# A change to a kernel

A Trainium2 kernel in raw Bass. Each change is traced through the code before it is run; then its result is given, and at the end why.

## The inputs

The reference program's inputs, by name, type and shape:

~~~text
x: float32 [16, 512, 128]
adj: float32 [512, 512]
L0_gnn_alpha_train: float32 [512]
L0_gnn_w: float32 [128, 128]
L0_gnn_d: float32 [128]
L0_gnn_fc_in_w: float32 [128, 128]
L0_gnn_fc_in_b: float32 [128]
L1_gnn_W_lin: float32 [128, 128]
L1_gnn_W_val: float32 [128, 128]
L1_gnn_a: float32 [4, 32]
L1_gnn_W_out: float32 [128, 128]
L1_gnn_src: int32 [256]
L1_gnn_dst: int32 [256]
~~~

## The kernel

This version passes the check below. Parts that the changes do not touch are left out, as marked.

~~~python
from contextlib import ExitStack
from math import comb
import concourse.bass as bass
from concourse import mybir
ALU = mybir.AluOpType
ACT = mybir.ActivationFunctionType
AX_X = mybir.AxisListType.X
F32 = mybir.dt.float32
F32R = mybir.dt.float32r
BF16 = mybir.dt.bfloat16
I32 = mybir.dt.int32
U32 = mybir.dt.uint32
P = 128
STEPS = 8
DT = 1.0 / STEPS
POW = 3
LN_EPS = 1e-5
LOG_EPS = 1e-8
SLOPE = 0.2
FAR = -1e30
LEAST = -3e38
def gnn_two_layers(nc, x, adj, alpha, w, d, fc_w, fc_b, W_lin, W_val, a, W_out, src, dst, out):
    B, N, D = x.shape
    E = src.shape[0]
    HEADS, DH = a.shape
    NT = N // P
    ET = E // P
    GB = 4
    NG = B // GB
    W = GB * D
    GH = GB * HEADS
    BLOCKS = (STEPS + POW) // POW
    assert D == P and N == NT * P and E == 2 * P and NT == 4 and BLOCKS == 3 and W == 512
    with ExitStack() as ctx:
        def sb(name, shape, dt=F32, where=ctx):
            return where.enter_context(nc.sbuf_tensor(name, shape, dt))
        def sem(name):
            return ctx.enter_context(nc.semaphore(name))
        X = sb("X", [P, NG, GB, NT, D])
        MT = [sb(f"MT{j}_{k}", [P, NT, N], F32R) for j in (1, 2, 3) for k in ("hi", "lo")]
        M1h, M1l, M2h, M2l, M3h, M3l = MT
        Zh = sb("Zh", [P, POW, BLOCKS * D], F32R)
        Zl = sb("Zl", [P, POW, BLOCKS * D], F32R)
        TB = sb("TB", [P, NT, D])
        gat = sb("gat", [P, NT, 2 * E], F32R)
        scat = sb("scat", [P, ET, N], F32R)
# ... lines 47 to 50 left out
        apad = sb("apad", [P, GB, GH])
        lgrow = sb("lgrow", [GH, E])
        far = sb("far", [GH, E + 1], BF16)
        same = sb("same", [GH, E + 1], BF16)
        mean1 = sb("mean1", [P, NG * GB * NT])
        rstd1 = sb("rstd1", [P, NG * GB * NT])
        stats = sb("stats", [P, GB * NT, 6])
        lnw = sb("lnw", [P, 6, GB * NT])
# ... lines 59 to 67 left out
        selr = sb("selr", [GH, GB, P], F32R)
        atth = sb("atth", [GH, E], F32R)
        attl = sb("attl", [GH, E], F32R)
        sm = [sb(f"sm{i}", [GH, E]) for i in range(3)]
        with ExitStack() as before:
            lr = sb("lr", [P, 2 * E], F32, before)
            lrt = sb("lrt", [P, 2 * E], F32, before)
        avh = sb("avh", [P, 2, E], F32R)
        avl = sb("avl", [P, 2, E], F32R)
        with ExitStack() as early:
            A = sb("A", [P, NT, N], F32, early)
# ... lines 79 to 101 left out
        B1 = sb("B1", [P, NT, W])
        Ch = sb("Ch", [P, NT, W], F32R)
        Cl = sb("Cl", [P, NT, W], F32R)
        Gh = sb("Gh", [P, 2, 2 * E], F32R)
        Gl = sb("Gl", [P, 2, 2 * E], F32R)
# ... lines 107 to 114 left out
        norm2 = sb("norm2", [P, 2, GB * NT])
# ... lines 116 to 128 left out
        bank = [ctx.enter_context(nc.psum_tensor(f"bank{i}", [P, 512], F32)) for i in range(8)]
        PV, PZ, PA, PL = bank[0:2], bank[2:4], bank[4:6], bank[6:8]
        VB = PV + PA[1:2]
# ... lines 132 to 139 left out
            """.split()
        S = type("Semaphores", (), {n: sem(n) for n in names})
        ld_adj = [sem(f"ld_adj{h}") for h in range(2)]
        x_loaded = [sem(f"x_loaded{g}") for g in range(NG)]
        x_d = x.rearrange("(g b) (p t) d -> g p b t d", b=GB, t=NT)
        out_d = out.rearrange("(g b) (p t) d -> g p b t d", b=GB, t=NT)
        def xg(g, b=None, t=None):
            v = X[:, bass.ds(g, 1), :, :, :]
            if t is None:
                return v[:, :, b, :, :].rearrange("p o t d -> p (o t) d")
            if b is None:
                return v[:, :, :, t, :].rearrange("p o b d -> p (o b) d")
            return v[:, :, b, t, :].rearrange("p o d -> p (o d)")
        def ht(t):
            return (lrt if t % 2 else lr)[:, :]
        def gather_bank(b, last):
            return (PL + PV if last else PL + PL)[b][:, :]
        def gathered(p, last):
            if last:
                return B2h[:, 2 * p:2 * p + 2, :], B2l[:, 2 * p:2 * p + 2, :]
            return Gh[:, :, :], Gl[:, :, :]
        def weighted(p):
            return (Gh[:, 0, :], Gl[:, 0, :]) if p else (
                avh[:, :, :].rearrange("p b e -> p (b e)"), avl[:, :, :].rearrange("p b e -> p (b e)"))
        def leaked(p, last):
            return B1[:, 0, :] if last and p else lr[:, :]
        def sloped(p, last):
            return B1[:, 1, :] if last and p else lrt[:, :]
        def project_banks(p, last):
            return PV if last and p else PL
        def part(t):
            return slice(t * P, (t + 1) * P)
        block = ctx.enter_context(nc.Block())
        @block.sync
        def _(sp):
            for t in range(0, NT, 2):
                sp.dma_start(A[:, t:t + 2, :], adj.rearrange("(p t) m -> p t m", t=NT)[:, t:t + 2, :]).then_inc(ld_adj[t // 2], 16)
            sp.wait_ge(S.ld_alpha, 16)
            sp.dma_start(X[:, 0, :, :, :], x_d[0]).then_inc(x_loaded[0], 16)
            for i, m in enumerate((W_lin, W_val, W_out)):
                sp.dma_start(wraw[:, 1 + i, :], m).then_inc(S.ld_l1, 16)
            sp.dma_start(small[:, 5:6], a.rearrange("h (e o) -> (h e) o", o=1)).then_inc(S.ld_a, 16)
            for g in range(1, NG):
                sp.dma_start(X[:, g, :, :, :], x_d[g]).then_inc(x_loaded[g], 16)
            for i, e in enumerate((src, dst)):
                sp.dma_start(irow[:, i, :], e.partition_broadcast(P)).then_inc(S.ld_idx, 16)
                sp.dma_start(icol[:, i, :], e.rearrange("(p t) -> p t", t=ET)).then_inc(S.ld_idx, 16)
            with sp.Fori(0, NG - 1) as g:
                sp.wait_ge(S.s_out, g * NT + NT)
                sp.dma_start(out_d[bass.ds(g, 1)].rearrange("o p b t d -> (o p) b t d"),
                             X[:, bass.ds(g, 1), :, :, :].rearrange("p o b t d -> p (o b) t d")).then_inc(S.stored, 16)
            for t in range(NT):
                sp.wait_ge(S.s_out, (NG - 1) * NT + t + 1)
                sp.dma_start(out_d[NG - 1][:, :, t, :], X[:, NG - 1, :, t, :]).then_inc(S.stored, 16)
            sp.wait_ge(S.stored, 16 * (NG - 1 + NT))
        @block.gpsimd
        def _(pool):
            exact = dict(allow_small_or_imprecise_dtypes=True)
# ... lines 198 to 230 left out
            def body(g, last):
                x0_norm(g, 2)
                x0_norm(g, 3)
                if not last:
                    x0_norm(g + 1, 0)
                add_bias(g)
                if not last:
                    x0_norm(g + 1, 1)
# ... lines 239 to 244 left out
        def _(pe):
            def product(o, ah, al, bh, bl, start, stop):
                pe.matmul(o, ah, bh, start=start, stop=False)
                pe.matmul(o, ah, bl, start=False, stop=False)
                return pe.matmul(o, al, bh, start=False, stop=stop)
# ... lines 250 to 381 left out
            def cube(g, t, stage):
# ... lines 383 to 394 left out
                for m in range(NT):
                    if t == 0 and stage == 1:
                        pe.wait_ge(S.z_lo, g * (GB * NT) + ((GB - 1) * NT + m + 1))
                    elif t == 0:
                        pe.wait_ge(S.c_lo, g * NT + (m + 1))
                    mm = product(PA[t % 2][:, :], M3h[:, m, part(t)], M3l[:, m, part(t)], bh[:, m, :], bl[:, m, :],
                                 m == 0, m == NT - 1)
                mm.then_inc(S.a1_mm if stage == 1 else S.a2_mm, 1)
            def gather(g, b, last=False):
                if b == 2 and not last:
                    pe.wait_ge(S.u_lr, g * 2 + 1)
                elif b == 3 and not last:
                    pe.wait_ge(S.q_cp, g * 2 + 1)
                o = gather_bank(b, last)
                for t in range(NT):
                    if b == 0:
                        pe.wait_ge(S.h_lo, g * NT + (t + 1))
                    pe.matmul(o, Ch[:, t, part(b)], gat[:, t, :], start=(t == 0), stop=False)
                    mm = pe.matmul(o, Cl[:, t, part(b)], gat[:, t, :], start=False, stop=(t == NT - 1))
                mm.then_inc(S.g_mm, 1)
            def project(g, p, last=False):
                pe.wait_ge(S.g_lo, g * GB + (2 * p + 2))
                gh, gl = gathered(p, last)
                ub, qb = project_banks(p, last)
                product(ub[:, :], linh[:, :], linl[:, :], gh[:, :, 0:E], gl[:, :, 0:E], True, True).then_inc(S.u_mm, 1)
                product(qb[:, :], valh[:, :], vall[:, :], gh[:, :, E:2 * E], gl[:, :, E:2 * E], True, True).then_inc(S.q_mm, 1)
            def scores(g, p, last=False):
                pe.wait_ge(S.u_lr, g * 2 + (p + 1))
                if p == 0:
                    pe.wait_ge(S.a2_out, g * NT + NT)
                for b in range(2 * p, 2 * p + 2):
                    mm = pe.matmul(PA[0][0:GH, 0:E], apad[:, b, :], leaked(p, last)[:, (b % 2) * E:(b % 2 + 1) * E],
                                   start=(b == 0), stop=(b == GB - 1))
                mm.then_inc(S.e_mm, 1)
            def spread(g, p, last=False):
                if p == 0:
                    pe.wait_ge(S.attn_ready, g + 1)
                if not last:
                    pe.wait_ge(S.z_lo, (g + 1) * (GB * NT) + (GB * NT - 1 + p))
                for b in range(2 * p, 2 * p + 2):
                    for m in (atth, attl):
                        mm = pe.matmul(PZ[p][:, (b % 2) * E:(b % 2 + 1) * E], selr[:, b, :], m[:, :],
                                       start=(m is atth), stop=(m is attl))
                mm.then_inc(S.bc_mm, 1)
            def project_out(g, p, last=False):
                pe.wait_ge(S.av_lo, g * 2 + (p + 1))
                if p == 0:
                    pe.wait_ge(S.u_lr, g * 2 + 2)
                    pe.wait_ge(S.q_cp, g * 2 + 2)
                vh, vl = weighted(p)
                for t in range(ET):
                    for b in range(2 * p, 2 * p + 2):
                        at = slice((b % 2) * E + t * P, (b % 2) * E + (t + 1) * P)
                        mm = product(PL[t][:, part(b)], vh[:, at], vl[:, at],
                                     outh[:, :], outl[:, :], True, True)
                mm.then_inc(S.y_mm, 1)
            def scatter(g, t):
                if t >= 2:
                    pe.wait_ge(S.s_out, g * NT + (t - 1))
                if t == 1:
                    pe.wait_ge(S.y_lo, g * ET + 2)
                for r in range(ET):
                    if t == 0:
                        pe.wait_ge(S.y_lo, g * ET + (r + 1))
                    pe.matmul(PL[t % 2][:, :], scat[:, r, part(t)], Gh[:, r, :], start=(r == 0), stop=False)
                    mm = pe.matmul(PL[t % 2][:, :], scat[:, r, part(t)], Gl[:, r, :], start=False, stop=(r == ET - 1))
                mm.then_inc(S.s_mm, 1)
            def first_body():
                powers(0, 0)
                powers(0, 1)
                setup_square(3, 0, NT - 1)
# ... lines 466 to 483 left out
            def body(g, last):
# ... lines 485 to 507 left out
                cube(g, 3, 1)
                project_out(l, 0)
                project_out(l, 1)
                for t in range(NT):
                    cube(g, t, 2)
                    if t and not last:
                        scatter(l, t - 1)
                for t in range(0 if last else NT - 1, NT):
                    scatter(l, t)
            setup_features()
            setup_transposes(2, NT)
            setup_square(2, 0, NT)
# ... lines 520 to 522 left out
                body(g, False)
            body(NG - 1, True)
            l = NG - 1
            for b in range(GB):
                gather(l, b, True)
            for p in range(2):
                project(l, p, True)
            for p in range(2):
                scores(l, p, True)
            for p in range(2):
                spread(l, p, True)
            for p in range(2):
                project_out(l, p, True)
            for t in range(NT):
                scatter(l, t)
        @block.scalar
        def _(act):
            def copy(o, i):
                return act.activation(o, i, ACT.Copy)
            def x0_round(g, b):
# ... lines 543 to 547 left out
            def powers(g, b, j0=0, j1=POW):
                n = g * GB + b
                for j in range(j0, j1):
                    act.wait_ge(S.v_mm, g * (GB * POW) + (b * POW + j + 1))
                    if j == 0 and not (type(g) is int and g == 0 and b < 2):
                        act.wait_ge(S.z_mm, n * NT - NT)
                    copy(Vh[:, b % 2, j, :], VB[j][:, :]).then_inc(S.v_hi, 1)
# ... lines 555 to 572 left out
            def second_std(g):
                act.wait_ge(S.ln2_var, g + 1)
                act.activation(lnw[:, 4, :], lnw[:, 3, :], ACT.Sqrt).then_inc(S.ln2_std, 1)
# ... lines 576 to 580 left out
            def gather(g, b, last=False):
                act.wait_ge(S.g_mm, g * GB + (b + 1))
                if b == 2 and not last:
                    act.wait_ge(S.q_mm, g * 2 + 1)
                copy(gathered(b // 2, last)[0][:, b % 2, :], gather_bank(b, last)).then_inc(S.g_hi, 1)
            def project(g, p, last=False):
                act.wait_ge(S.u_mm, g * 2 + (p + 1))
                ub, qb = project_banks(p, last)
                act.activation(sloped(p, last), ub[:, :], ACT.Copy, scale=SLOPE).then_inc(S.u_t, 1)
                act.wait_ge(S.q_mm, g * 2 + (p + 1))
                copy(vv[:, 2 * p:2 * p + 2, :].rearrange("p b e -> p (b e)"), qb[:, :]).then_inc(S.q_cp, 1)
            def exponent(g):
                act.wait_ge(S.e_shift, g + 1)
                act.activation(sm[2][:, :], sm[1][:, :], ACT.Exp).then_inc(S.e_exp, 1)
            def attention_round(g):
                act.wait_ge(S.att_full, g + 1)
                copy(atth[:, :], sm[1][:, :]).then_inc(S.att_hi, 1)
            def weigh(g, p, last=False):
                act.wait_ge(S.av_f, g * 2 + (p + 1))
                copy(weighted(p)[0],
                     vv[:, 2 * p:2 * p + 2, :].rearrange("p b e -> p (b e)")).then_inc(S.av_hi, 1)
            def edge_out(g, t):
                if t == 0:
                    act.wait_ge(S.y_mm, g * 2 + 2)
                copy(Gh[:, t, :], PL[t][:, :]).then_inc(S.y_hi, 1)
            def setup():
                act.dma_start(small[:, 0:NT], alpha.rearrange("(p t) -> p t", t=NT)).then_inc(S.ld_alpha, 16)
                act.dma_start(wraw[:, 0, :], w).then_inc(S.ld_w, 16)
                act.dma_start(small[:, 4:5], d.rearrange("(p o) -> p o", o=1)).then_inc(S.ld_cols, 16)
# ... lines 610 to 697 left out
            def body(g, last):
# ... lines 699 to 735 left out
                    x0_round(g + 1, 1)
                for t in range(ET):
                    edge_out(l, t)
                second_std(g)
            setup()
            first_body()
            with act.Fori(1, NG - 1) as g:
                body(g, False)
            body(NG - 1, True)
            l = NG - 1
            for t in range(NT):
                second_round(l, t)
            for b in range(GB):
                gather(l, b, True)
            for p in range(2):
                project(l, p, True)
            exponent(l)
            attention_round(l)
            for p in range(2):
                weigh(l, p, True)
            for t in range(ET):
                edge_out(l, t)
        @block.vector
        def _(dve):
            def tt(o, x_, y_, op):
                return dve.tensor_tensor(o, x_, y_, op)
            def ts(o, x_, s1, s2, op0, op1=None):
                return dve.tensor_scalar(o, x_, s1, s2, op0, op1) if op1 is not None else dve.tensor_scalar(o, x_, s1, s2, op0)
            def stt(o, x_, s, y_, op0, op1):
                return dve.scalar_tensor_tensor(out=o, in0=x_, scalar=s, in1=y_, op0=op0, op1=op1)
            def low(o, v, hi):
                return tt(o, v, hi.bitcast(F32), ALU.subtract)
            def norm_mean(count, step, var, mean_out):
                st = stats[:, :, :]
                me, ve, mo, vo = st[:, :, 1], st[:, :, 2], st[:, :, 4], st[:, :, 5]
                tt(lnw[:, 0, :], me, mo, ALU.add)
                tt(lnw[:, 1, :], me, mo, ALU.subtract)
                tt(lnw[:, 2, :], ve, vo, ALU.add).then_inc(step, 1)
                dve.wait_ge(step, count + 1)
                tt(lnw[:, 1, :], lnw[:, 1, :], lnw[:, 1, :], ALU.mult)
                ts(mean_out, lnw[:, 0, :], 0.5, None, ALU.mult).then_inc(step, 1)
                dve.wait_ge(step, count + 2)
                stt(lnw[:, 2, :], lnw[:, 1, :], D / 4.0, lnw[:, 2, :], ALU.mult, ALU.add).then_inc(step, 1)
                dve.wait_ge(step, count + 3)
                ts(lnw[:, 3, :], lnw[:, 2, :], 1.0 / D, LN_EPS, ALU.mult, ALU.add).then_inc(var, 1)
            def norm_rstd(g, count, step, std, rstd_out):
                dve.wait_ge(std, g + 1)
                dve.reciprocal(lnw[:, 5, :], lnw[:, 4, :]).then_inc(step, 1)
                dve.wait_ge(step, count + 4)
                tt(lnw[:, 0, :], lnw[:, 5, :], lnw[:, 5, :], ALU.mult).then_inc(step, 1)
                dve.wait_ge(step, count + 5)
                tt(lnw[:, 0, :], lnw[:, 0, :], lnw[:, 3, :], ALU.mult).then_inc(step, 1)
                dve.wait_ge(step, count + 6)
                ts(lnw[:, 0, :], lnw[:, 0, :], -0.5, 1.5, ALU.mult, ALU.add).then_inc(step, 1)
                dve.wait_ge(step, count + 7)
                tt(rstd_out, lnw[:, 5, :], lnw[:, 0, :], ALU.mult).then_inc(step, 1)
                dve.wait_ge(step, count + NORM_STEPS)
            NORM_STEPS = 8
            def first_stats(g, b):
# ... lines 795 to 816 left out
            def x0_low(g, b):
                dve.wait_ge(S.x0_hi, g * GB + (b + 1))
                stt(x0l[:, b % 2, :, :].rearrange("p t d -> p (t d)"), xt[:, :], 0.0,
                    x0h[:, b % 2, :, :].rearrange("p t d -> p (t d)").bitcast(F32), ALU.max, ALU.subtract).then_inc(S.x0_lo, 1)
            def powers(g, b, j0=0, j1=POW):
                for j in range(j0, j1):
                    dve.wait_ge(S.v_hi, g * (GB * POW) + (b * POW + j + 1))
                    low(Vl[:, b % 2, j, :], VB[j][:, :], Vh[:, b % 2, j, :]).then_inc(S.v_lo, 1)
# ... lines 825 to 835 left out
            def first_layer(g, t):
                dve.wait_ge(S.tb_added, g * NT + (t + 1))
                dve.wait_ge(S.a2_mm, g * NT + (t + 1))
                tt(xg(g, None, t), PA[t % 2][:, :].rearrange("p (b d) -> p b d", b=GB), xg(g, None, t), ALU.add).then_inc(S.a2_out, 1)
                dve.wait_ge(S.a2_out, g * NT + (t + 1))
                dve.memset(carrier[:, :], 0.0)
                for b in range(GB):
                    mm = dve.bn_stats(stats[:, b * NT + t, :], xg(g, b, t))
                mm.then_inc(S.ln2_step, 1)
            L2 = NT + NORM_STEPS
            def second_mean(g):
                dve.wait_ge(S.ln2_step, g * L2 + NT)
                norm_mean(g * L2 + NT, S.ln2_step, S.ln2_var, norm2[:, 0, :])
            def second_rstd(g):
                norm_rstd(g, g * L2 + NT, S.ln2_step, S.ln2_std, norm2[:, 1, :])
# ... lines 851 to 858 left out
            def second_low(g, t):
                dve.wait_ge(S.h_hi, g * NT + (t + 1))
                stt(Cl[:, t, :], ht(t), 0.0, Ch[:, t, :].bitcast(F32), ALU.max, ALU.subtract).then_inc(S.h_lo, 1)
            def gather(g, b, last=False):
                dve.wait_ge(S.g_hi, g * GB + (b + 1))
                gh, gl = gathered(b // 2, last)
                low(gl[:, b % 2, :], gather_bank(b, last), gh[:, b % 2, :]).then_inc(S.g_lo, 1)
            def leaky(g, p, last=False):
                dve.wait_ge(S.u_t, g * 2 + (p + 1))
                tt(leaked(p, last), project_banks(p, last)[0][:, :], sloped(p, last), ALU.max).then_inc(S.u_lr, 1)
            SOFT = 7
            def scan(o, mask, v, first, op0, op1):
                return dve.tensor_tensor_scan(o, mask, v, first, op0, op1)
# ... lines 872 to 888 left out
            def softmax_divide(g, half):
                dve.wait_ge(S.soft_step, g * SOFT + 5 + half)
                dve.reciprocal(sm[0][:, half * P:(half + 1) * P], sm[1][:, half * P:(half + 1) * P]).then_inc(S.soft_step, 1)
                if half:
                    dve.wait_ge(S.soft_step, g * SOFT + 7)
                    tt(sm[1][:, :], sm[2][:, :], sm[0][:, :], ALU.mult).then_inc(S.att_full, 1)
            def attention_low(g):
                dve.wait_ge(S.att_hi, g + 1)
                low(attl[:, :], sm[1][:, :], atth[:, :]).then_inc(S.attn_ready, 1)
            def weigh(g, p):
                dve.wait_ge(S.bc_mm, g * 2 + (p + 1))
                v = vv[:, 2 * p:2 * p + 2, :].rearrange("p b e -> p (b e)")
                tt(v, PZ[p][:, :], v, ALU.mult).then_inc(S.av_f, 1)
            def weigh_low(g, p, last=False):
                dve.wait_ge(S.av_hi, g * 2 + (p + 1))
                hi_, lo_ = weighted(p)
                low(lo_, vv[:, 2 * p:2 * p + 2, :].rearrange("p b e -> p (b e)"), hi_).then_inc(S.av_lo, 1)
            def edge_out(g, t):
                dve.wait_ge(S.y_hi, g * ET + (t + 1))
                low(Gl[:, t, :], PL[t][:, :], Gh[:, t, :]).then_inc(S.y_lo, 1)
            def second_layer(g, t):
                dve.wait_ge(S.s_mm, g * NT + (t + 1))
                tt(xg(g, None, t), PL[t % 2][:, :].rearrange("p (b d) -> p b d", b=GB), xg(g, None, t), ALU.add).then_inc(S.s_out, 1)
            def setup():
                dve.wait_ge(S.iota_done, 1)
                ts(ident[:, :], idgrid, 0.0, None, ALU.is_equal).then_inc(S.id_done, 1)
                ts(stack[:, 0, D:2 * D], idgrid, 0.0, None, ALU.is_equal).then_inc(S.r_sb, 1)
                ts(identr[:, :], idgrid, 0.0, None, ALU.is_equal)
                dve.wait_ge(S.sig_done, 1)
                ts(scol_col[:, :], small[:, 16:16 + NT], DT / 2, None, ALU.mult)
                ts(ccol[:, :], small[:, 16:16 + NT], -DT / 2, 1.0 - DT, ALU.mult, ALU.add).then_inc(S.m_step, 1)
                for t in range(NT):
                    if t == 2:
# ... lines 922 to 1164 left out
            def body(g, last):
# ... lines 1166 to 1225 left out
                    x0_low(g + 1, 1)
                for t in range(ET):
                    edge_out(l, t)
                for t in range(NT):
                    first_layer(g, t)
                    if t and not last:
                        second_layer(l, t - 1)
                second_mean(g)
                for t in range(0 if last else NT - 1, NT):
                    second_layer(l, t)
            setup()
            first_body()
            with dve.Fori(1, NG - 1) as g:
                body(g, False)
            body(NG - 1, True)
            l = NG - 1
            second_rstd(l)
            for t in range(NT):
                second_norm(l, t)
                if t:
                    second_low(l, t - 1)
            second_low(l, NT - 1)
            for b in range(GB):
                gather(l, b, True)
            for p in range(2):
                leaky(l, p, True)
            softmax_max(l)
            softmax_shift(l)
            for h in range(2):
                softmax_sum(l, h)
            for h in range(2):
                softmax_divide(l, h)
            attention_low(l)
            for p in range(2):
                weigh(l, p)
            for p in range(2):
                weigh_low(l, p, True)
            for t in range(ET):
                edge_out(l, t)
            for t in range(NT):
                second_layer(l, t)
def kernel(x, adj, L0_gnn_alpha_train, L0_gnn_w, L0_gnn_d, L0_gnn_fc_in_w, L0_gnn_fc_in_b,
           L1_gnn_W_lin, L1_gnn_W_val, L1_gnn_a, L1_gnn_W_out, L1_gnn_src, L1_gnn_dst):
    import numpy as np
# ... lines 1270 to 1276 left out
    for name, value in given.items():
        v = np.ascontiguousarray(value)
        arrays[f"in_{name}"] = v
        args.append(nc.dram_tensor(f"in_{name}", v.shape, mybir.dt.from_np(v.dtype), kind="ExternalInput").ap())
    out = nc.dram_tensor("out", arrays["in_x"].shape, F32, kind="ExternalOutput").ap()
# ... lines 1282 to 1284 left out
~~~

## The check

Each version is built for the chip and then run in the instruction-level simulator with its race detector on. The run must end, and the outputs must be finite and agree with the reference within bounds. A version can fail by a data race, a semaphore race, a deadlock, NaN or inf, wrong values, a read of memory that it has not written, or a refusal by the build. The simulator fills memory that was never written with NaN and refuses most reads of bytes that still belong to an earlier tile.

## Change 1, to the kernel above

~~~diff
--- before.py
+++ after.py
@@ -140,6 +140,10 @@
             """.split()
         S = type("Semaphores", (), {n: sem(n) for n in names})
         ld_adj = [sem(f"ld_adj{h}") for h in range(2)]
+        E_ = type("EndSemaphores", (), {n: sem("end_" + n) for n in
+                                        "a_mm x1 h_t h_hi h_lo y_hi y_lo s_mm s_out".split()})
+        end_ln, end_var, end_std, end_steps, end_shift, end_exp, end_full = [
+            [sem(f"end_{n}{h}") for h in range(2)] for n in "ln var std soft shift exp full".split()]
         x_loaded = [sem(f"x_loaded{g}") for g in range(NG)]
         x_d = x.rearrange("(g b) (p t) d -> g p b t d", b=GB, t=NT)
         out_d = out.rearrange("(g b) (p t) d -> g p b t d", b=GB, t=NT)
@@ -152,21 +156,44 @@
             return v[:, :, b, t, :].rearrange("p o d -> p (o d)")
         def ht(t):
             return (lrt if t % 2 else lr)[:, :]
+        HW = W // 2
+        def half(h):
+            return slice(h * HW, (h + 1) * HW)
+        def xh(h, t):
+            return X[:, NG - 1, 2 * h:2 * h + 2, t, :]
+        def pairs(v):
+            return v.rearrange("p (b d) -> p b d", b=2)
+        def end_cube_bank(t):
+            return (PA + PV)[t]
+        def end_scatter_bank(h, t):
+            return (PA + (PV if h else PL))[t]
+        def end_ht(t):
+            return (lr, lrt)[t // 2][:, (t % 2) * HW:(t % 2 + 1) * HW]
+        def end_softmax(h):
+            if h == 0:
+                return sm[0][:, :], sm[1][:, :], sm[2][:, :], atth[:, :], attl[:, :]
+            return (B1[0:GH, 2, 0:E], B1[0:GH, 2, E:2 * E], B1[0:GH, 3, 0:E],
+                    Ch[0:GH, 1, 0:E], Cl[0:GH, 1, 0:E])
         def gather_bank(b, last):
-            return (PL + PV if last else PL + PL)[b][:, :]
+            return (PA + PV if last else PL + PL)[b][:, :]
         def gathered(p, last):
             if last:
                 return B2h[:, 2 * p:2 * p + 2, :], B2l[:, 2 * p:2 * p + 2, :]
             return Gh[:, :, :], Gl[:, :, :]
-        def weighted(p):
-            return (Gh[:, 0, :], Gl[:, 0, :]) if p else (
-                avh[:, :, :].rearrange("p b e -> p (b e)"), avl[:, :, :].rearrange("p b e -> p (b e)"))
+        def weighted(p, last):
+            if p == 0:
+                return avh[:, :, :].rearrange("p b e -> p (b e)"), avl[:, :, :].rearrange("p b e -> p (b e)")
+            return (Ch[:, 0, :], Cl[:, 0, :]) if last else (Gh[:, 0, :], Gl[:, 0, :])
         def leaked(p, last):
             return B1[:, 0, :] if last and p else lr[:, :]
         def sloped(p, last):
             return B1[:, 1, :] if last and p else lrt[:, :]
         def project_banks(p, last):
-            return PV if last and p else PL
+            return PZ if last and p else PL
+        def spread_bank(p, last):
+            return (PV if last else PZ)[p]
+        def scatter_bank(t, spare):
+            return (PL + (PZ if spare else PL))[t]
         def part(t):
             return slice(t * P, (t + 1) * P)
         block = ctx.enter_context(nc.Block())
@@ -188,10 +215,12 @@
                 sp.wait_ge(S.s_out, g * NT + NT)
                 sp.dma_start(out_d[bass.ds(g, 1)].rearrange("o p b t d -> (o p) b t d"),
                              X[:, bass.ds(g, 1), :, :, :].rearrange("p o b t d -> p (o b) t d")).then_inc(S.stored, 16)
-            for t in range(NT):
-                sp.wait_ge(S.s_out, (NG - 1) * NT + t + 1)
-                sp.dma_start(out_d[NG - 1][:, :, t, :], X[:, NG - 1, :, t, :]).then_inc(S.stored, 16)
-            sp.wait_ge(S.stored, 16 * (NG - 1 + NT))
+            sp.wait_ge(E_.s_out, NT)
+            sp.dma_start(out_d[NG - 1][:, 0:2], X[:, NG - 1, 0:2, :, :]).then_inc(S.stored, 16)
+            for t in range(2, NT + 1, 2):
+                sp.wait_ge(E_.s_out, NT + t)
+                sp.dma_start(out_d[NG - 1][:, 2:4, t - 2:t, :], X[:, NG - 1, 2:4, t - 2:t, :]).then_inc(S.stored, 16)
+            sp.wait_ge(S.stored, 16 * (NG - 1 + 3))
         @block.gpsimd
         def _(pool):
             exact = dict(allow_small_or_imprecise_dtypes=True)
@@ -401,18 +430,24 @@
                                  m == 0, m == NT - 1)
                 mm.then_inc(S.a1_mm if stage == 1 else S.a2_mm, 1)
             def gather(g, b, last=False):
+                if last:
+                    pe.wait_ge(E_.x1, NT + b + 1)
                 if b == 2 and not last:
                     pe.wait_ge(S.u_lr, g * 2 + 1)
                 elif b == 3 and not last:
                     pe.wait_ge(S.q_cp, g * 2 + 1)
                 o = gather_bank(b, last)
                 for t in range(NT):
-                    if b == 0:
+                    if last and b % 2 == 0:
+                        pe.wait_ge(E_.h_lo, NT * (b // 2) + t + 1)
+                    elif b == 0:
                         pe.wait_ge(S.h_lo, g * NT + (t + 1))
                     pe.matmul(o, Ch[:, t, part(b)], gat[:, t, :], start=(t == 0), stop=False)
                     mm = pe.matmul(o, Cl[:, t, part(b)], gat[:, t, :], start=False, stop=(t == NT - 1))
                 mm.then_inc(S.g_mm, 1)
             def project(g, p, last=False):
+                if last and p == 0:
+                    pe.wait_ge(S.s_out, g * NT)
                 pe.wait_ge(S.g_lo, g * GB + (2 * p + 2))
                 gh, gl = gathered(p, last)
                 ub, qb = project_banks(p, last)
@@ -420,45 +455,70 @@
                 product(qb[:, :], valh[:, :], vall[:, :], gh[:, :, E:2 * E], gl[:, :, E:2 * E], True, True).then_inc(S.q_mm, 1)
             def scores(g, p, last=False):
                 pe.wait_ge(S.u_lr, g * 2 + (p + 1))
-                if p == 0:
+                if p == 0 and not last:
                     pe.wait_ge(S.a2_out, g * NT + NT)
                 for b in range(2 * p, 2 * p + 2):
-                    mm = pe.matmul(PA[0][0:GH, 0:E], apad[:, b, :], leaked(p, last)[:, (b % 2) * E:(b % 2 + 1) * E],
-                                   start=(b == 0), stop=(b == GB - 1))
+                    mm = pe.matmul(PA[p if last else 0][0:GH, 0:E], apad[:, b, :], leaked(p, last)[:, (b % 2) * E:(b % 2 + 1) * E],
+                                   start=(b == 0 or (last and b == 2)), stop=(b == GB - 1 or (last and b == 1)))
                 mm.then_inc(S.e_mm, 1)
             def spread(g, p, last=False):
-                if p == 0:
-                    pe.wait_ge(S.attn_ready, g + 1)
+                if last or p == 0:
+                    pe.wait_ge(S.attn_ready, g + 1 + p)
                 if not last:
                     pe.wait_ge(S.z_lo, (g + 1) * (GB * NT) + (GB * NT - 1 + p))
                 for b in range(2 * p, 2 * p + 2):
-                    for m in (atth, attl):
-                        mm = pe.matmul(PZ[p][:, (b % 2) * E:(b % 2 + 1) * E], selr[:, b, :], m[:, :],
-                                       start=(m is atth), stop=(m is attl))
+                    for i, m in enumerate(end_softmax(p)[3:] if last else (atth[:, :], attl[:, :])):
+                        mm = pe.matmul(spread_bank(p, last)[:, (b % 2) * E:(b % 2 + 1) * E], selr[:, b, :], m,
+                                       start=(i == 0), stop=(i == 1))
                 mm.then_inc(S.bc_mm, 1)
             def project_out(g, p, last=False):
                 pe.wait_ge(S.av_lo, g * 2 + (p + 1))
-                if p == 0:
-                    pe.wait_ge(S.u_lr, g * 2 + 2)
-                    pe.wait_ge(S.q_cp, g * 2 + 2)
-                vh, vl = weighted(p)
+                if last or p == 0:
+                    pe.wait_ge(S.u_lr, g * 2 + (p + 1 if last else 2))
+                    pe.wait_ge(S.q_cp, g * 2 + (p + 1 if last else 2))
+                vh, vl = weighted(p, last)
                 for t in range(ET):
                     for b in range(2 * p, 2 * p + 2):
                         at = slice((b % 2) * E + t * P, (b % 2) * E + (t + 1) * P)
-                        mm = product(PL[t][:, part(b)], vh[:, at], vl[:, at],
+                        mm = product(project_banks(p, last)[t][:, part(b)], vh[:, at], vl[:, at],
                                      outh[:, :], outl[:, :], True, True)
                 mm.then_inc(S.y_mm, 1)
-            def scatter(g, t):
-                if t >= 2:
+            def scatter(g, t, spare):
+                if t >= 2 and not spare:
                     pe.wait_ge(S.s_out, g * NT + (t - 1))
                 if t == 1:
                     pe.wait_ge(S.y_lo, g * ET + 2)
                 for r in range(ET):
                     if t == 0:
                         pe.wait_ge(S.y_lo, g * ET + (r + 1))
-                    pe.matmul(PL[t % 2][:, :], scat[:, r, part(t)], Gh[:, r, :], start=(r == 0), stop=False)
-                    mm = pe.matmul(PL[t % 2][:, :], scat[:, r, part(t)], Gl[:, r, :], start=False, stop=(r == ET - 1))
+                    o = scatter_bank(t, spare)[:, :]
+                    pe.matmul(o, scat[:, r, part(t)], Gh[:, r, :], start=(r == 0), stop=False)
+                    mm = pe.matmul(o, scat[:, r, part(t)], Gl[:, r, :], start=False, stop=(r == ET - 1))
                 mm.then_inc(S.s_mm, 1)
+            def end_cube(h):
+                for t in range(NT):
+                    if h == 0 and t == 0:
+                        pe.wait_ge(S.a1_sum, NG * NT - 1)
+                        pe.wait_ge(S.v_lo, NG * GB * POW)
+                    if h:
+                        pe.wait_ge(E_.x1, t + 1)
+                    for m in range(NT):
+                        if h == 0 and t == 0:
+                            pe.wait_ge(S.c_lo, (NG - 1) * NT + m + 1)
+                        mm = product(end_cube_bank(t)[:, 0:HW], M3h[:, m, part(t)], M3l[:, m, part(t)],
+                                     Ch[:, m, half(h)], Cl[:, m, half(h)], m == 0, m == NT - 1)
+                    mm.then_inc(E_.a_mm, 1)
+            def end_scatter(h):
+                for t in range(NT):
+                    o = end_scatter_bank(h, t)[:, 0:HW]
+                    if h and t < 2:
+                        pe.wait_ge(E_.s_out, t + 1)
+                    for r in range(ET):
+                        if t == 0 or (t == 2 and h == 0):
+                            pe.wait_ge(E_.y_lo, h * ET + r + 1)
+                        pe.matmul(o, scat[:, r, part(t)], Gh[:, r, half(h)], start=(r == 0), stop=False)
+                        mm = pe.matmul(o, scat[:, r, part(t)], Gl[:, r, half(h)], start=False, stop=(r == ET - 1))
+                    mm.then_inc(E_.s_mm, 1)
             def first_body():
                 powers(0, 0)
                 powers(0, 1)
@@ -508,12 +568,16 @@
                 cube(g, 3, 1)
                 project_out(l, 0)
                 project_out(l, 1)
-                for t in range(NT):
-                    cube(g, t, 2)
-                    if t and not last:
-                        scatter(l, t - 1)
+                if last:
+                    end_cube(0)
+                    end_cube(1)
+                for t in range(NT):
+                    if not last:
+                        cube(g, t, 2)
+                        if t:
+                            scatter(l, t - 1, False)
                 for t in range(0 if last else NT - 1, NT):
-                    scatter(l, t)
+                    scatter(l, t, last)
             setup_features()
             setup_transposes(2, NT)
             setup_square(2, 0, NT)
@@ -523,18 +587,17 @@
                 body(g, False)
             body(NG - 1, True)
             l = NG - 1
-            for b in range(GB):
-                gather(l, b, True)
             for p in range(2):
+                gather(l, 2 * p, True)
+                gather(l, 2 * p + 1, True)
                 project(l, p, True)
-            for p in range(2):
                 scores(l, p, True)
-            for p in range(2):
-                spread(l, p, True)
-            for p in range(2):
-                project_out(l, p, True)
-            for t in range(NT):
-                scatter(l, t)
+            spread(l, 0, True)
+            project_out(l, 0, True)
+            end_scatter(0)
+            spread(l, 1, True)
+            project_out(l, 1, True)
+            end_scatter(1)
         @block.scalar
         def _(act):
             def copy(o, i):
@@ -597,12 +660,31 @@
                 copy(atth[:, :], sm[1][:, :]).then_inc(S.att_hi, 1)
             def weigh(g, p, last=False):
                 act.wait_ge(S.av_f, g * 2 + (p + 1))
-                copy(weighted(p)[0],
+                copy(weighted(p, last)[0],
                      vv[:, 2 * p:2 * p + 2, :].rearrange("p b e -> p (b e)")).then_inc(S.av_hi, 1)
             def edge_out(g, t):
                 if t == 0:
                     act.wait_ge(S.y_mm, g * 2 + 2)
                 copy(Gh[:, t, :], PL[t][:, :]).then_inc(S.y_hi, 1)
+            def end_round(h, t):
+                act.wait_ge(E_.h_t, h * NT + t + 1)
+                act.activation(Ch[:, t, half(h)], end_ht(t), ACT.Relu).then_inc(E_.h_hi, 1)
+            def end_sqrt(h):
+                act.wait_ge(end_var[h], 1)
+                act.activation(lnw[:, 4, 8 * h:8 * h + 8], lnw[:, 3, 8 * h:8 * h + 8], ACT.Sqrt).then_inc(end_std[h], 1)
+            def end_exponent(h):
+                _, shifted, raised, _, _ = end_softmax(h)
+                act.wait_ge(end_shift[h], 1)
+                act.activation(raised, shifted, ACT.Exp).then_inc(end_exp[h], 1)
+            def end_attention(h):
+                _, full, _, hi_, _ = end_softmax(h)
+                act.wait_ge(end_full[h], 1)
+                copy(hi_, full).then_inc(S.att_hi, 1)
+            def end_edges(h):
+                for t in range(ET):
+                    if t == 0:
+                        act.wait_ge(S.y_mm, (NG - 1) * 2 + h + 1)
+                    copy(Gh[:, t, half(h)], project_banks(h, True)[t][:, half(h)]).then_inc(E_.y_hi, 1)
             def setup():
                 act.dma_start(small[:, 0:NT], alpha.rearrange("(p t) -> p t", t=NT)).then_inc(S.ld_alpha, 16)
                 act.dma_start(wraw[:, 0, :], w).then_inc(S.ld_w, 16)
@@ -736,25 +818,36 @@
                     x0_round(g + 1, 1)
                 for t in range(ET):
                     edge_out(l, t)
-                second_std(g)
+                if not last:
+                    second_std(g)
             setup()
             first_body()
             with act.Fori(1, NG - 1) as g:
                 body(g, False)
             body(NG - 1, True)
             l = NG - 1
+            end_sqrt(0)
             for t in range(NT):
-                second_round(l, t)
-            for b in range(GB):
-                gather(l, b, True)
-            for p in range(2):
-                project(l, p, True)
-            exponent(l)
-            attention_round(l)
-            for p in range(2):
-                weigh(l, p, True)
-            for t in range(ET):
-                edge_out(l, t)
+                end_round(0, t)
+            end_sqrt(1)
+            for t in range(2):
+                end_round(1, t)
+            gather(l, 0, True)
+            end_round(1, 2)
+            gather(l, 1, True)
+            end_round(1, 3)
+            project(l, 0, True)
+            gather(l, 2, True)
+            gather(l, 3, True)
+            end_exponent(0)
+            project(l, 1, True)
+            end_attention(0)
+            end_exponent(1)
+            weigh(l, 0, True)
+            end_attention(1)
+            end_edges(0)
+            weigh(l, 1, True)
+            end_edges(1)
         @block.vector
         def _(dve):
             def tt(o, x_, y_, op):
@@ -765,30 +858,30 @@
                 return dve.scalar_tensor_tensor(out=o, in0=x_, scalar=s, in1=y_, op0=op0, op1=op1)
             def low(o, v, hi):
                 return tt(o, v, hi.bitcast(F32), ALU.subtract)
-            def norm_mean(count, step, var, mean_out):
-                st = stats[:, :, :]
+            def norm_mean(count, step, var, mean_out, cols=slice(0, GB * NT)):
+                st = stats[:, cols, :]
                 me, ve, mo, vo = st[:, :, 1], st[:, :, 2], st[:, :, 4], st[:, :, 5]
-                tt(lnw[:, 0, :], me, mo, ALU.add)
-                tt(lnw[:, 1, :], me, mo, ALU.subtract)
-                tt(lnw[:, 2, :], ve, vo, ALU.add).then_inc(step, 1)
+                tt(lnw[:, 0, cols], me, mo, ALU.add)
+                tt(lnw[:, 1, cols], me, mo, ALU.subtract)
+                tt(lnw[:, 2, cols], ve, vo, ALU.add).then_inc(step, 1)
                 dve.wait_ge(step, count + 1)
-                tt(lnw[:, 1, :], lnw[:, 1, :], lnw[:, 1, :], ALU.mult)
-                ts(mean_out, lnw[:, 0, :], 0.5, None, ALU.mult).then_inc(step, 1)
+                tt(lnw[:, 1, cols], lnw[:, 1, cols], lnw[:, 1, cols], ALU.mult)
+                ts(mean_out, lnw[:, 0, cols], 0.5, None, ALU.mult).then_inc(step, 1)
                 dve.wait_ge(step, count + 2)
-                stt(lnw[:, 2, :], lnw[:, 1, :], D / 4.0, lnw[:, 2, :], ALU.mult, ALU.add).then_inc(step, 1)
+                stt(lnw[:, 2, cols], lnw[:, 1, cols], D / 4.0, lnw[:, 2, cols], ALU.mult, ALU.add).then_inc(step, 1)
                 dve.wait_ge(step, count + 3)
-                ts(lnw[:, 3, :], lnw[:, 2, :], 1.0 / D, LN_EPS, ALU.mult, ALU.add).then_inc(var, 1)
-            def norm_rstd(g, count, step, std, rstd_out):
+                ts(lnw[:, 3, cols], lnw[:, 2, cols], 1.0 / D, LN_EPS, ALU.mult, ALU.add).then_inc(var, 1)
+            def norm_rstd(g, count, step, std, rstd_out, cols=slice(0, GB * NT)):
                 dve.wait_ge(std, g + 1)
-                dve.reciprocal(lnw[:, 5, :], lnw[:, 4, :]).then_inc(step, 1)
+                dve.reciprocal(lnw[:, 5, cols], lnw[:, 4, cols]).then_inc(step, 1)
                 dve.wait_ge(step, count + 4)
-                tt(lnw[:, 0, :], lnw[:, 5, :], lnw[:, 5, :], ALU.mult).then_inc(step, 1)
+                tt(lnw[:, 0, cols], lnw[:, 5, cols], lnw[:, 5, cols], ALU.mult).then_inc(step, 1)
                 dve.wait_ge(step, count + 5)
-                tt(lnw[:, 0, :], lnw[:, 0, :], lnw[:, 3, :], ALU.mult).then_inc(step, 1)
+                tt(lnw[:, 0, cols], lnw[:, 0, cols], lnw[:, 3, cols], ALU.mult).then_inc(step, 1)
                 dve.wait_ge(step, count + 6)
-                ts(lnw[:, 0, :], lnw[:, 0, :], -0.5, 1.5, ALU.mult, ALU.add).then_inc(step, 1)
+                ts(lnw[:, 0, cols], lnw[:, 0, cols], -0.5, 1.5, ALU.mult, ALU.add).then_inc(step, 1)
                 dve.wait_ge(step, count + 7)
-                tt(rstd_out, lnw[:, 5, :], lnw[:, 0, :], ALU.mult).then_inc(step, 1)
+                tt(rstd_out, lnw[:, 5, cols], lnw[:, 0, cols], ALU.mult).then_inc(step, 1)
                 dve.wait_ge(step, count + NORM_STEPS)
             NORM_STEPS = 8
             def first_stats(g, b):
@@ -895,20 +988,82 @@
             def attention_low(g):
                 dve.wait_ge(S.att_hi, g + 1)
                 low(attl[:, :], sm[1][:, :], atth[:, :]).then_inc(S.attn_ready, 1)
-            def weigh(g, p):
+            def weigh(g, p, last=False):
                 dve.wait_ge(S.bc_mm, g * 2 + (p + 1))
                 v = vv[:, 2 * p:2 * p + 2, :].rearrange("p b e -> p (b e)")
-                tt(v, PZ[p][:, :], v, ALU.mult).then_inc(S.av_f, 1)
+                tt(v, spread_bank(p, last)[:, :], v, ALU.mult).then_inc(S.av_f, 1)
             def weigh_low(g, p, last=False):
                 dve.wait_ge(S.av_hi, g * 2 + (p + 1))
-                hi_, lo_ = weighted(p)
+                hi_, lo_ = weighted(p, last)
                 low(lo_, vv[:, 2 * p:2 * p + 2, :].rearrange("p b e -> p (b e)"), hi_).then_inc(S.av_lo, 1)
             def edge_out(g, t):
                 dve.wait_ge(S.y_hi, g * ET + (t + 1))
                 low(Gl[:, t, :], PL[t][:, :], Gh[:, t, :]).then_inc(S.y_lo, 1)
-            def second_layer(g, t):
+            def second_layer(g, t, spare=False):
                 dve.wait_ge(S.s_mm, g * NT + (t + 1))
-                tt(xg(g, None, t), PL[t % 2][:, :].rearrange("p (b d) -> p b d", b=GB), xg(g, None, t), ALU.add).then_inc(S.s_out, 1)
+                tt(xg(g, None, t), scatter_bank(t, spare)[:, :].rearrange("p (b d) -> p b d", b=GB), xg(g, None, t), ALU.add).then_inc(S.s_out, 1)
+            def end_first(h, t):
+                if h == 0:
+                    dve.wait_ge(S.tb_added, (NG - 1) * NT + t + 1)
+                dve.wait_ge(E_.a_mm, h * NT + t + 1)
+                tt(xh(h, t), pairs(end_cube_bank(t)[:, 0:HW]), xh(h, t), ALU.add).then_inc(E_.x1, 1)
+                dve.wait_ge(E_.x1, h * NT + t + 1)
+                for b in range(2 * h, 2 * h + 2):
+                    mm = dve.bn_stats(stats[:, b * NT + t, :], X[:, NG - 1, b, t, :])
+                mm.then_inc(end_ln[h], 1)
+            def end_mean(h):
+                dve.wait_ge(end_ln[h], NT)
+                norm_mean(NT, end_ln[h], end_var[h], norm2[:, 0, 8 * h:8 * h + 8], slice(8 * h, 8 * h + 8))
+            def end_rstd(h):
+                norm_rstd(0, NT, end_ln[h], end_std[h], norm2[:, 1, 8 * h:8 * h + 8], slice(8 * h, 8 * h + 8))
+            def end_norm(h, t):
+                if h:
+                    dve.wait_ge(E_.h_lo, t + 1)
+                for i in range(2):
+                    n = (2 * h + i) * NT + t
+                    mm = ts(end_ht(t)[:, part(i)], X[:, NG - 1, 2 * h + i, t, :], norm2[:, 0, n:n + 1], norm2[:, 1, n:n + 1],
+                            ALU.subtract, ALU.mult)
+                mm.then_inc(E_.h_t, 1)
+            def end_low(h, t):
+                dve.wait_ge(E_.h_hi, h * NT + t + 1)
+                stt(Cl[:, t, half(h)], end_ht(t), 0.0, Ch[:, t, half(h)].bitcast(F32), ALU.max, ALU.subtract).then_inc(E_.h_lo, 1)
+            def end_soft(h, step):
+                r0, r1, r2, hi_, lo_ = end_softmax(h)
+                done = end_steps[h]
+                if step == 0:
+                    dve.wait_ge(S.e_mm, (NG - 1) * 2 + h + 1)
+                    tt(r0, PA[h][0:GH, 0:E], lgrow[:, :], ALU.add).then_inc(done, 1)
+                elif step == 1:
+                    dve.wait_ge(done, 1)
+                    scan(r1, far[:, 0:E], r0, LEAST, ALU.add, ALU.max).then_inc(done, 1)
+                elif step == 2:
+                    dve.wait_ge(done, 2)
+                    scan(r2[:, ::-1], far[:, 1:E + 1][:, ::-1], r1[:, ::-1], LEAST, ALU.add, ALU.max).then_inc(done, 1)
+                elif step == 3:
+                    dve.wait_ge(done, 3)
+                    tt(r1, r0, r2, ALU.subtract).then_inc(end_shift[h], 1)
+                elif step == 4:
+                    dve.wait_ge(end_exp[h], 1)
+                    scan(r0, same[:, 0:E], r2, 0.0, ALU.mult, ALU.add).then_inc(done, 1)
+                elif step == 5:
+                    dve.wait_ge(done, 4)
+                    scan(r1[:, ::-1], same[:, 1:E + 1][:, ::-1], r0[:, ::-1], 0.0, ALU.mult, ALU.max).then_inc(done, 1)
+                elif step == 6:
+                    dve.wait_ge(done, 5)
+                    dve.reciprocal(r0, r1).then_inc(done, 1)
+                elif step == 7:
+                    dve.wait_ge(done, 6)
+                    tt(r1, r2, r0, ALU.mult).then_inc(end_full[h], 1)
+                else:
+                    dve.wait_ge(S.att_hi, NG - 1 + h + 1)
+                    low(lo_, r1, hi_).then_inc(S.attn_ready, 1)
+            def end_edges(h):
+                for t in range(ET):
+                    dve.wait_ge(E_.y_hi, h * ET + t + 1)
+                    low(Gl[:, t, half(h)], project_banks(h, True)[t][:, half(h)], Gh[:, t, half(h)]).then_inc(E_.y_lo, 1)
+            def end_second(h, t):
+                dve.wait_ge(E_.s_mm, h * NT + t + 1)
+                tt(xh(h, t), pairs(end_scatter_bank(h, t)[:, 0:HW]), xh(h, t), ALU.add).then_inc(E_.s_out, 1)
             def setup():
                 dve.wait_ge(S.iota_done, 1)
                 ts(ident[:, :], idgrid, 0.0, None, ALU.is_equal).then_inc(S.id_done, 1)
@@ -1226,44 +1381,85 @@
                     x0_low(g + 1, 1)
                 for t in range(ET):
                     edge_out(l, t)
-                for t in range(NT):
-                    first_layer(g, t)
-                    if t and not last:
-                        second_layer(l, t - 1)
-                second_mean(g)
-                for t in range(0 if last else NT - 1, NT):
-                    second_layer(l, t)
+                if not last:
+                    for t in range(NT):
+                        first_layer(g, t)
+                        if t:
+                            second_layer(l, t - 1)
+                    second_mean(g)
+                    second_layer(l, NT - 1)
             setup()
             first_body()
             with dve.Fori(1, NG - 1) as g:
                 body(g, False)
             body(NG - 1, True)
             l = NG - 1
-            second_rstd(l)
             for t in range(NT):
-                second_norm(l, t)
-                if t:
-                    second_low(l, t - 1)
-            second_low(l, NT - 1)
-            for b in range(GB):
-                gather(l, b, True)
-            for p in range(2):
-                leaky(l, p, True)
-            softmax_max(l)
-            softmax_shift(l)
-            for h in range(2):
-                softmax_sum(l, h)
-            for h in range(2):
-                softmax_divide(l, h)
-            attention_low(l)
-            for p in range(2):
-                weigh(l, p)
-            for p in range(2):
-                weigh_low(l, p, True)
-            for t in range(ET):
-                edge_out(l, t)
+                end_first(0, t)
+            end_mean(0)
+            end_first(1, 0)
+            end_rstd(0)
+            end_norm(0, 0)
+            end_norm(0, 1)
+            end_low(0, 0)
+            end_first(1, 1)
+            end_low(0, 1)
+            end_norm(0, 2)
+            end_norm(0, 3)
+            end_low(0, 2)
+            end_first(1, 2)
+            end_low(0, 3)
+            end_first(1, 3)
+            end_mean(1)
+            second_layer(l - 1, 0, True)
+            second_layer(l - 1, 1, True)
+            end_rstd(1)
+            end_norm(1, 0)
+            end_norm(1, 1)
+            end_low(1, 0)
+            gather(l, 0, True)
+            end_low(1, 1)
+            end_norm(1, 2)
+            end_norm(1, 3)
+            gather(l, 1, True)
+            end_low(1, 2)
+            end_low(1, 3)
+            second_layer(l - 1, 2, True)
+            second_layer(l - 1, 3, True)
+            leaky(l, 0, True)
+            end_soft(0, 0)
+            end_soft(0, 1)
+            gather(l, 2, True)
+            end_soft(0, 2)
+            end_soft(0, 3)
+            gather(l, 3, True)
+            end_soft(0, 4)
+            leaky(l, 1, True)
+            end_soft(0, 5)
+            end_soft(1, 0)
+            end_soft(0, 6)
+            end_soft(1, 1)
+            end_soft(0, 7)
+            end_soft(1, 2)
+            end_soft(0, 8)
+            end_soft(1, 3)
+            weigh(l, 0, True)
+            end_soft(1, 4)
+            weigh_low(l, 0, True)
+            end_soft(1, 5)
+            end_soft(1, 6)
+            end_soft(1, 7)
+            end_edges(0)
+            end_soft(1, 8)
+            weigh(l, 1, True)
+            end_second(0, 0)
+            end_second(0, 1)
+            weigh_low(l, 1, True)
+            end_second(0, 2)
+            end_second(0, 3)
+            end_edges(1)
             for t in range(NT):
-                second_layer(l, t)
+                end_second(1, t)
 def kernel(x, adj, L0_gnn_alpha_train, L0_gnn_w, L0_gnn_d, L0_gnn_fc_in_w, L0_gnn_fc_in_b,
            L1_gnn_W_lin, L1_gnn_W_val, L1_gnn_a, L1_gnn_W_out, L1_gnn_src, L1_gnn_dst):
     import numpy as np
~~~

### Trace

**Step 1. Inventory of the diff.**
- Semaphores: nine in `E_`, seven pairs (`end_ln` to `end_full`), 23 in all.
- Helpers: halves of W=512 (HW=256), `end_cube_bank` PA+PV, `end_scatter_bank` PA+PL or PA+PV, `end_ht` in lr/lrt, `end_softmax(1)` in B1, Ch, Cl. Last-group banks: gather PA+PV, projection p=1 PZ, spread PV, scatter of group NG-2 PL+PZ. `weighted(1, last)` is Ch/Cl row 0.
- SP: last group is stored in three DMAs.
- PE: new waits in gather, project, spread, project_out; `end_cube`, `end_scatter`; reordered tail.
- ACT: `end_*` functions, `second_std` not issued for the last group, new tail.
- DVE: `cols` in the norms, `end_*` functions, last-body tail removed, new tail.

**Step 2. Names and semaphore totals.** The seven targets match seven words. The hardware has 256 semaphores per core, of which some are reserved; the existing names are left out, so their total cannot be formed, but 23 is modest. No SBUF or PSUM tensor is added.

**Step 3. May `end_cube(0)` overwrite its banks?** It writes PA[0], PA[1], PV[0], PV[1], columns 0:256. `a1_sum >= NG*NT-1` covers stage-1 t=2 in PA[0]. PA[1] held t=3; before t=1 is reached, t=0 has waited for `c_lo` up to (NG-1)*4+4, which implies that the last sum was read, as far as names show (middle_sum is left out). `v_lo >= NG*GB*POW` frees PV. `end_cube(1)` waits `E_.x1 >= t+1`, incremented by the add that reads bank t. That closes the reuse.

**Step 4. Is Ch overwritten while `end_cube(1)` reads it?** `end_round(0,t)` writes columns 0:256; `end_cube(1)` reads 256:512. `end_round(1,0)` follows `end_rstd(1)`, which needs four `end_ln[1]` increments from `end_first(1,0..3)`, each after its `a_mm`. So all readers of the second half have finished.

**Step 5. Norm counts.** `end_ln[h]`: 4 from bn_stats, mean takes it to 5, 6, 7, rstd to 8, 9, 10, 11, 12. The waits are count+1..+3, then +4..+8 with count=4. `std >= 0+1` matches one Sqrt. Statistics index b*NT+t puts b=0,1 in 0:8 and b=2,3 in 8:16, as `cols` says. lnw and norm2 halves are disjoint, and `end_norm` uses n=(2h+i)*4+t. The removed carrier memset fed no printed value; bn_stats still stands behind `wait_ge(E_.x1, ...)`, whose increment is on the producing add. `tb_added` is awaited for all four t at h=0, covering h=1.

**Step 6. The lr/lrt storage.** `before` closes before avh and avl are allocated, so avh and avl plausibly share lr and lrt. Could `end_norm(0,0)` hit avh while PE reads it for group NG-2? PE's `project_out(l,0)` precedes `end_cube(0)`, and matmuls complete in order, so `a_mm` closes that.
`end_norm(1,t)` waits `h_lo >= t+1`, behind both readers of the slot.
ACT's `project(l,0)` writes all of lrt. DVE's `end_low(1,2)` and `(1,3)` read it after `gather(l,1)`, so `g_lo` alone would not suffice. PE's project waits `S.s_out >= g*NT`; the last such increment is `second_layer(l-1,3)`, after `end_low(1,3)` in DVE's strict FIFO. Closed through `u_mm`.
`weigh(l,0)` writes avh only after `scores(l,0)` has read lr, through `e_mm` and the softmax. avl is written after `leaky(l,0)` read lrt.

**Step 7. PSUM in the rest of the tail.**
- scatter of NG-2, t=2,3 in PZ: `project_out(l,0/1)` waited `av_lo`, which follows `weigh`'s reads of PZ. PL[0] and PL[1] are guarded by y_lo 1 and 2.
- gather b=0..3: `x1 >= 5..8` matches `end_first(1,b)`.
- `project(l,0)` in PL and `project(l,1)` in PZ: `s_out >= (NG-1)*4` covers all four second_layer reads.
- scores: PA[0] after g_lo 2, PA[1] after g_lo 4; start at b=0 and b=2, stop at b=1 and b=3, so each bank has its own group.
- spread in PV[0], PV[1]: g_lo 4 was awaited by `project(l,1)`.
- project_out p=0: PL columns 0:256; p=1: PZ columns 256:512, guarded by u_lr and q_cp at p+1. `end_edges(h)` reads `half(h)`, the same columns.
- `end_scatter(0)` t=1 overwrites PA[1], read by `end_soft(1,0)`. That read precedes `end_soft(0,8)`, whose attn_ready PE waited for. PL is free after y_lo 2.
- `end_scatter(1)`: PA waits `E_.s_out` 1, 2; PV is behind av_lo of both weighs.

No two engines are left in one bank at once by these waits.

**Step 8. Softmax halves.** Could the unused rows hold stale data? Each score matmul has GH output columns through `apad[:, b, :]`, so all GH rows of `PA[h][0:GH, 0:E]` are written. Steps 0,1,2 bring `done` to 3; step 3 waits 3; steps 4,5,6 bring 4,5,6 and the next waits agree. Exp overwrites r2 after step 3 has read it. Step 5 overwrites r1 after Exp. B1 rows 2,3 are written before use. Ch[0:GH,1,0:256] was last read by gathers 0 and 1. The softmax_max and softmax_sum lines are left out, so their scan forms cannot be compared; forward then backward max, then running sum and backward max, give the segment maximum and total. Spread passes F32R tiles on both sides.

**Step 9. Who orders vv?** ACT writes both halves in `project(l,0)` and `project(l,1)`, before `end_attention(0)`. DVE's `end_soft(0,8)` waits `att_hi >= NG` before `weigh`. Group NG-2 left att_hi at NG-1, so NG and NG+1 are exact, and spread's `g+1+p` matches.

**Step 10. Ch row 0 and Gh.** `weigh(l,1)` writes Ch[:,0,:] after all gathers. `end_edges(1)` writes Gh half 1 while `end_scatter(0)` reads half 0. scatter of NG-2 precedes in PE order.

**Step 11. Deadlock walk.** DVE `gather(l,0)` needs ACT gather 0, behind `end_round(1,1)`, whose h_t 6 is already out. PE needs x1 5 and h_lo 1..4: out, and spare scatters do not wait s_out.
DVE `gather(l,1)` needs ACT `end_round(1,2)`; h_t 7 is out. `end_low(1,3)` needs h_hi 8, right after.
`leaky(0)` needs s_out, just issued. `end_soft(0,4)` needs ACT exponent 0, behind gathers 2 and 3 already fed. `end_soft(1,0)` needs scores 1, behind `leaky(1)`, earlier on DVE. `end_soft(0,8)` needs ACT attention 0, free after `end_soft(0,7)`. ACT exponent 1 gets shift[1] before DVE waits in `end_soft(1,4)`. `weigh_low(0)` needs ACT weigh 0, fed by the earlier `weigh(l,0)`. `end_edges(0)` needs y_mm, behind av_lo 1: done. PE `spread(1)` waits for `end_soft(1,8)`, which needs only ACT attention 1. `end_second(0,0..3)` need `end_scatter(0)`, issued before `spread(1)`. `end_scatter(1)` then receives s_out 1,2 and y_lo 3,4. No cycle.

**Step 12. Removed increments and stores.** The last group no longer raises a2_mm, a2_out, h_lo or ln2_std; printed waiters at that value are skipped or replaced. Pool's add_bias is left out, but it formerly had to precede a2_out. SP waits E_.s_out 4, 6, 8 and stored 16*(NG-1+3): NG-1 plus three DMAs. Shapes [P,2,4,D] and [P,2,2,D] agree on both sides.

**Step 13. Weighing.** No fault was found. The riskiest new access is ACT's write of lrt in `project(l,0)` against `end_low(1,3)`; `pe.wait_ge(S.s_out, g * NT)` closes it. Residual risk lies in the left-out a1_sum, pool and B1 users. The forecast is a pass.

Verdict before the run: it passes the check (chance of passing: 88 in 100).

### Result

The version passed the check.

## Why change 1 passed

A near version deadlocked:

~~~text
DeadlockException: Deadlock detected!
simulate(): machine quiescent with 34 timeline(s) still parked — deadlock:
  core 0 I-2315: parked on SemWait { wait: SyncWait { sync_type: semaphore, id: 188, ant_name: Some("attn_ready"), wait_mode: sem_ge_imm, wait_value: Some(4), wait_reg: None }, receive_overhead_ns: 29 }
  core 0 I-3032: parked on SemWait { wait: SyncWait { sync_type: semaphore, id: 219, ant_name: Some("end_shift1"), wait_mode: sem_ge_imm, wait_value: Some(1), wait_reg: None }, receive_overhead_ns: 8 }
[cut]
~~~

From that version to this one:

~~~diff
--- before.py
+++ after.py
@@ -842,6 +842,6 @@
             end_exponent(0)
             project(l, 1, True)
+            end_attention(0)
             end_exponent(1)
-            end_attention(0)
             weigh(l, 0, True)
             end_attention(1)
~~~

The new tail interleaves two softmax halves on engines that each issue in order, so the most fragile point is the scalar engine's order. The vector engine runs `end_soft(0, 8)` before `end_soft(1, 3)`. The first waits for `S.att_hi`, raised by `end_attention(0)`; the second raises `end_shift[1]`, which `end_exponent(1)` waits for. The scalar stream must therefore issue `end_attention(0)` before `end_exponent(1)`, as it does here.

The near version swaps them. Its scalar engine stops at `act.wait_ge(end_shift[h], 1)` with h=1, and the message shows the wait on `end_shift1` for 1. The vector engine, stopped in `end_soft(0, 8)`, never reaches `end_soft(1, 3)`; that wait is likely among the cut lines. `low(lo_, r1, hi_).then_inc(S.attn_ready, 1)` stays unissued, so the tensor engine's `spread(l, 0, True)` stays parked. The printed `attn_ready` wait for 4 fits `g + 1 + p` with p=0 and NG=4. The deciding rule comes from the code, with the PSUM page's strict FIFO for these two engines: no wait may stand ahead of the increment that its own producer needs.

The trace in hindsight. The forecast was right. Step 11 decided it: "`end_soft(0,8)` needs ACT attention 0, free after `end_soft(0,7)`", followed by exponent 1 receiving its shift before the vector engine waits in `end_soft(1,4)`. Those are the two links the near version breaks. Step 2 left the semaphore total open and the build settles it. Steps 3, 8 and 12 leaned on left-out lines (`middle_sum`, `softmax_max`, `softmax_sum`, `add_bias`), and step 6 supposed where avh and avl lie; the pass settles these for the simulator only, and the chip is not run.

To carry over. When a change interleaves two independent chains over in-order engines, check every pair of neighbouring calls on one engine against the other engine's order: a wait for the second chain must not precede the increment that the first chain needs in order to release it.
